# A change to a kernel

A Trainium2 kernel in Tile for eight cores. Each change is traced through the code before it is run; then its result is given, and at the end why.

## The inputs

From the reference program:

~~~python
kernel_name = 'mk_xattn_ffn_d1_seqx_r4_301bf4'
~~~

The reference program's inputs, by name, type and shape, before any split over the cores:

~~~text
x: bfloat16 [4, 512, 512]
ctx_1024: bfloat16 [4, 512, 256]
L0_xattn_Wq: bfloat16 [128, 256]
L0_xattn_bq: bfloat16 [128]
L0_xattn_Wk: bfloat16 [128, 256]
L0_xattn_bk: bfloat16 [128]
L0_ffn_gate_w: bfloat16 [512, 1536]
L0_ffn_up_w: bfloat16 [512, 1536]
L0_ffn_down_w: bfloat16 [1536, 512]
L0_ffn_gate_scale: bfloat16 [1536]
L0_ffn_up_scale: bfloat16 [1536]
L0_ffn_down_scale: bfloat16 [512]
~~~

## The kernel

This version passes the check below.

~~~python
from concourse import mybir
from concourse.masks import make_identity
BF = mybir.dt.bfloat16
F32 = mybir.dt.float32
U16 = mybir.dt.uint16
ALU = mybir.AluOpType
ACTF = mybir.ActivationFunctionType
AX = mybir.AxisListType
ET = mybir.EngineType
GROUPS = [list(range(8))]
def input_shard_spec():
    ab = ("core_a", "core_b")
    return {
        "x": (ab, "hbm", None),
        "ctx_1024": (ab, None, None),
        "L0_ffn_gate_w": (ab, "hbm"),
        "L0_ffn_up_w": (ab, "hbm"),
        "L0_ffn_down_w": (ab, "hbm"),
    }
def kernel(tc, ins, outs):
    nc = tc.nc
    out = outs[0]
    x_d, ctx_d = ins["x"], ins["ctx_1024"]
    gw_d, uw_d, dw_d = ins["L0_ffn_gate_w"], ins["L0_ffn_up_w"], ins["L0_ffn_down_w"]
    v, a, g, pe = nc.vector, nc.scalar, nc.gpsimd, nc.tensor
    with tc.sbuf_pool(name="sb", bufs=1) as sb, tc.psum_pool(name="ps", bufs=1) as ps, tc.manual_schedule(
        engines={ET.PE, ET.DVE, ET.Activation, ET.Pool, ET.SP}
    ):
        def S(shape, dt, name):
            return sb.tile(shape, dt, name=name)
        def P(shape, dt, tag, bufs):
            return ps.tile(shape, dt, tag=tag, bufs=bufs, name="ps_" + tag)
        ctx_sb = S([128, 4, 256], BF, "ctx_sb")
        wqk_sb = S([128, 2, 256], BF, "wqk_sb")
        bqk = S([1, 2, 128], BF, "bqk")
        ones = S([1, 512], BF, "ones")
        rows = S([24, 128], BF, "rows")
        x_sb = S([128, 2, 512], BF, "x_sb")
        gw = S([128, 768], BF, "gw")
        uw = S([128, 768], BF, "uw")
        dw = S([128, 3, 256], BF, "dw")
        dsc = S([128, 512], BF, "dsc")
        ident = S([128, 128], BF, "ident")
        mhalf = S([128, 1], F32, "mhalf")
        warm = S([128, 512], BF, "warm")
        order = [(0, 0), (1, 0), (0, 1), (1, 1), (0, 2), (1, 2), (2, 0), (2, 1), (2, 2)]
        mine = [[S([128, 256], BF, f"m{w}{c}") for c in range(3)] for w in range(3)]
        allw = [[S([128, 8, 256], BF, f"aw{w}{c}") for c in range(3)] for w in range(3)]
        oall = [[S([128, 8, 256], BF, f"oa{j}{h}") for h in range(2)] for j in range(2)]
        ob = [[S([128, 256], BF, f"ob{j}{h}") for h in range(2)] for j in range(2)]
        pieces = [(j, h) for j in range(2) for h in range(2)]
        cc_cm = tc.collective(
            replica_groups=GROUPS,
            sems=13,
            shared_outs=[allw[w][c][:] for w, c in order] + [oall[j][h][:] for j, h in pieces],
        )
        cc = cc_cm.__enter__()
        inc = [0]
        def send(i, dst, src):
            inc[0] = cc.remote_dma_broadcast_einops(dst[:], src[:], remote_sem=cc.sems[i], repeat="R p f -> S p R f")
        def send_w(i):
            w, c = order[i]
            send(i, allw[w][c], mine[w][c])
        ctx_v = ctx_d[0].rearrange("(k p) c -> p k c", p=128)
        rowv = lambda name: ins[name].rearrange("(o d) -> o d", o=1)
        nc.sync.dma_start(out=ctx_sb[:, 0:2, :], in_=ctx_v[:, 0:2, :])
        a.dma_start(out=ctx_sb[:, 2:4, :], in_=ctx_v[:, 2:4, :])
        nc.sync.dma_start(out=wqk_sb[:, 0, :], in_=ins["L0_xattn_Wq"][:, :])
        a.dma_start(out=wqk_sb[:, 1, :], in_=ins["L0_xattn_Wk"][:, :])
        nc.sync.dma_start(out=bqk[:, 0, :], in_=rowv("L0_xattn_bq"))
        a.dma_start(out=bqk[:, 1, :], in_=rowv("L0_xattn_bk"))
        nc.sync.dma_start(out=x_sb[:], in_=x_d[0].rearrange("(j p) n -> p j n", p=128))
        nc.sync.dma_start(out=gw[:], in_=gw_d[:, :])
        nc.sync.dma_start(out=uw[:], in_=uw_d[:, :])
        nc.sync.dma_start(out=dw[:], in_=dw_d.rearrange("(k p) c -> p k c", p=128))
        v.memset(warm[:], 0.0)
        v.memset(ones[:], 1.0)
        make_identity(nc, ident[:])
        g.memset(mhalf[:], -0.5)
        def warmup(n, cols=128, tag="x", bufs=4):
            wps = P([128, 512], F32, tag, bufs)
            for _ in range(n):
                pe.matmul(wps[:, 0:cols], lhsT=warm[:, 0:128], rhs=warm[:, 0:cols], start=True, stop=True)
        warmup(4, 512, "t", 2)
        ex = [S([128, 768], BF, f"ex{w}") for w in range(3)]
        wfull = (gw[:], uw[:], dw[:].rearrange("p k c -> p (k c)"))
        def quant_exp(w, c0, c1):
            cs = slice(c0 * 256, c1 * 256)
            v.tensor_scalar(out=ex[w][:, cs].bitcast(U16), in0=wfull[w][:, cs].bitcast(U16), scalar1=0x7F80, scalar2=None, op0=ALU.bitwise_and)
            v.tensor_scalar(out=ex[w][:, cs], in0=ex[w][:, cs], scalar1=2.0 ** -6, scalar2=24.0, op0=ALU.max, op1=ALU.mult)
        def quant_round(eng, w, c):
            t = sb.tile([128, 256], BF, tag="qt", bufs=3, name="qt")
            e = ex[w][:, c * 256:(c + 1) * 256]
            eng.tensor_tensor(out=t[:], in0=wfull[w][:, c * 256:(c + 1) * 256], in1=e, op=ALU.add)
            eng.tensor_tensor(out=mine[w][c][:], in0=t[:], in1=e, op=ALU.subtract)
        ctxT = S([128, 2, 512], BF, "ctxT")
        for h in range(2):
            p = P([128, 2, 256], BF, "t", 2)
            for nk in range(2):
                for ck in range(2):
                    pe.transpose(p[:, ck, nk * 128:(nk + 1) * 128], ctx_sb[:, 2 * h + nk, ck * 128:(ck + 1) * 128], ident[:])
            (v.tensor_copy if h == 0 else a.copy)(out=ctxT[:, :, h * 256:(h + 1) * 256], in_=p[:])
        wT = S([128, 2, 2, 128], BF, "wT")
        p = P([128, 2, 2, 128], BF, "a", 2)
        for w in range(2):
            for ck in range(2):
                pe.transpose(p[:, w, ck, :], wqk_sb[:, w, ck * 128:(ck + 1) * 128], ident[:])
        v.tensor_copy(out=wT[:], in_=p[:])
        qkT = S([128, 2, 512], BF, "qkT")
        for w in (1, 0):
            p = P([128, 512], F32, "x", 4)
            for ck in range(2):
                pe.matmul(p[:], lhsT=wT[:, w, ck, :], rhs=ctxT[:, ck, :], start=ck == 0, stop=False)
            pe.matmul(p[:], lhsT=bqk[:, w, :], rhs=ones[:], start=False, stop=True)
            (v.tensor_copy if w == 0 else a.copy)(out=qkT[:, w, :], in_=p[:])
        attnT = S([128, 4, 512], BF, "attnT")
        xnT = S([128, 4, 256], BF, "xnT")
        eng_e = {}
        e_s = {}
        def energy(mt):
            p = P([128, 512], F32, *(("a", 2) if mt < 2 else ("x", 4)))
            pe.matmul(p[:], lhsT=qkT[:, 0, mt * 128:(mt + 1) * 128], rhs=qkT[:, 1, :], start=True, stop=True)
            eng_e[mt] = p
        def rowmax(mt):
            nmax = S([128, 1], F32, f"nmax{mt}")
            v.tensor_reduce(out=nmax[:], in_=eng_e[mt][:], axis=AX.X, op=ALU.max, negate=True)
            e = S([128, 512], BF, f"e{mt}")
            ssum = S([128, 1], F32, f"ssum{mt}")
            a.activation(out=e[:], in_=eng_e[mt][:], func=ACTF.Exp, bias=nmax[:], accum_out=ssum[:])
            e_s[mt] = (e, ssum)
        def norm(mt):
            e, ssum = e_s[mt]
            rs = S([128, 1], F32, f"rs{mt}")
            v.reciprocal(out=rs[:], in_=ssum[:])
            en = S([128, 512], BF, f"en{mt}")
            v.tensor_scalar(out=en[:], in0=e[:], scalar1=rs[:], scalar2=None, op0=ALU.mult)
            p = P([128, 4, 128], BF, "t", 2)
            for nk in range(4):
                pe.transpose(p[:, nk, :], en[:, nk * 128:(nk + 1) * 128], ident[:])
            return p
        def evac(mt, p, eng):
            (v.tensor_copy if eng == 0 else a.copy)(out=attnT[:, :, mt * 128:(mt + 1) * 128], in_=p[:])
        x2p = [[None, None], [None, None]]
        def residual(hh):
            for j in range(2):
                x2p[j][hh] = P([128, 256], F32, "x", 4)
                pe.matmul(x2p[j][hh][:], lhsT=ident[:], rhs=x_sb[:, j, hh * 256:(hh + 1) * 256], start=True, stop=False)
        def xm(mt):
            for j in range(2):
                for nk in range(4):
                    pe.matmul(
                        x2p[j][mt // 2][:, (mt % 2) * 128:(mt % 2 + 1) * 128], lhsT=xnT[:, nk, j * 128:(j + 1) * 128],
                        rhs=attnT[:, nk, mt * 128:(mt + 1) * 128], start=False, stop=(mt % 2 == 1 and nk == 3),
                    )
        def stats_rstd(mv, name):
            rstd = S([128, 1], F32, name)
            v.tensor_scalar(out=mv[:, 1:2], in0=mv[:, 1:2], scalar1=1e-5, scalar2=None, op0=ALU.add)
            g.tensor_tensor(out=rstd[:], in0=mv[:, 1:2], in1=mhalf[:], op=ALU.pow)
            return rstd
        st1 = S([128, 2, 6], F32, "st1")
        mv1 = [S([128, 2], F32, f"mv1{j}") for j in range(2)]
        rst1 = []
        xn = S([128, 2, 512], BF, "xn")
        def ln1_stats(j):
            v.bn_stats(out=st1[:, j, :], in_=x_sb[:, j, :])
        def ln1_aggr(j):
            v.bn_aggr(out=mv1[j][:], in_=st1[:, j, :])
            rst1.append(stats_rstd(mv1[j], f"rstd1{j}"))
        def ln1_norm(j):
            v.tensor_scalar(out=xn[:, j, :], in0=x_sb[:, j, :], scalar1=mv1[j][:, 0:1], scalar2=rst1[j][:], op0=ALU.subtract, op1=ALU.mult)
        def xn_T(j):
            p = P([128, 4, 128], BF, "a", 2)
            for nk in range(4):
                pe.transpose(p[:, nk, :], xn[:, j, nk * 128:(nk + 1) * 128], ident[:])
            a.copy(out=xnT[:, :, j * 128:(j + 1) * 128], in_=p[:])
        for mt in range(4):
            energy(mt)
        ln1_stats(0)
        rowmax(0)
        rowmax(1)
        ln1_stats(1)
        ln1_aggr(0)
        ln1_aggr(1)
        pt0 = norm(0)
        rowmax(2)
        quant_exp(0, 0, 1)
        quant_exp(1, 0, 1)
        quant_round(g, 0, 0)
        send_w(0)
        evac(0, pt0, 0)
        pt1 = norm(1)
        ln1_norm(0)
        ln1_norm(1)
        rowmax(3)
        xn_T(0)
        xn_T(1)
        evac(1, pt1, 0)
        pt2 = norm(2)
        quant_round(g, 1, 0)
        send_w(1)
        sdum = S([128, 1], F32, "sdum")
        a.activation(out=sdum[:], in_=mhalf[:], func=ACTF.Silu)
        residual(0)
        xm(0)
        evac(2, pt2, 0)
        pt3 = norm(3)
        xm(1)
        st2 = S([128, 2, 2, 6], F32, "st2")
        mv2 = [S([128, 2], F32, f"mv2{j}") for j in range(2)]
        rst2 = [None, None]
        v.bn_stats(out=st2[:, 0, 0, :], in_=x2p[0][0][:])
        evac(3, pt3, 0)
        residual(1)
        xm(2)
        xm(3)
        v.bn_stats(out=st2[:, 1, 0, :], in_=x2p[1][0][:])
        quant_exp(0, 1, 3)
        quant_round(g, 0, 1)
        send_w(2)
        warmup(6, 128, "a", 2)
        xc = S([128, 2, 512], BF, "xc")
        hs = [slice(0, 256), slice(256, 512)]
        dgl = [S([128, 128], BF, f"dgl{j}") for j in range(2)]
        def ln2_stats(j):
            v.bn_stats(out=st2[:, j, 1, :], in_=x2p[j][1][:])
            v.bn_aggr(out=mv2[j][:], in_=st2[:, j, :, :])
            rst2[j] = stats_rstd(mv2[j], f"rstd2{j}")
        def ln2_diag(j):
            v.tensor_scalar(out=dgl[j][:], in0=ident[:], scalar1=rst2[j][:], scalar2=(-1.0, 1.0)[j], op0=ALU.mult, op1=ALU.mult)
        xlT = S([128, 4, 256], BF, "xlT")
        def ln2_T(j):
            for k2 in range(2):
                p = P([128, 2, 128], F32, ("t", "a")[k2], 2)
                for hk in range(2):
                    pe.matmul(p[:, hk, :], lhsT=xc[:, j, (2 * k2 + hk) * 128:(2 * k2 + hk + 1) * 128], rhs=dgl[j][:], start=True, stop=True)
                (v.tensor_copy if k2 == 0 else a.copy)(out=xlT[:, 2 * k2:2 * k2 + 2, j * 128:(j + 1) * 128], in_=p[:])
        ln2_stats(0)
        ln2_stats(1)
        for hh in range(2):
            a.activation(out=xc[:, 0, hs[hh]], in_=x2p[0][hh][:], func=ACTF.Identity, bias=mv2[0][:, 0:1], scale=-1.0)
        ln2_diag(0)
        for hh in range(2):
            v.tensor_scalar(out=xc[:, 1, hs[hh]], in0=x2p[1][hh][:], scalar1=mv2[1][:, 0:1], scalar2=None, op0=ALU.subtract)
        ln2_diag(1)
        ln2_T(0)
        ln2_T(1)
        g.dma_start(out=rows[0:12, :], in_=ins["L0_ffn_gate_scale"].rearrange("(o d) -> o d", d=128))
        g.dma_start(out=rows[12:24, :], in_=ins["L0_ffn_up_scale"].rearrange("(o d) -> o d", d=128))
        g.dma_start(
            out=dsc[:], in_=ins["L0_ffn_down_scale"].rearrange("(o d) -> o d", o=1).broadcast_to([128, 512])
        )
        sc = S([128, 24], F32, "sc")
        p = P([128, 24], BF, "t", 2)
        pe.transpose(p[:], rows[:], ident[:24, :24])
        v.tensor_copy(out=sc[:], in_=p[:])
        quant_exp(1, 1, 3)
        quant_round(g, 1, 1)
        send_w(3)
        quant_round(g, 0, 2)
        send_w(4)
        quant_round(g, 1, 2)
        send_w(5)
        x2 = S([128, 2, 512], F32, "x2")
        fT = S([128, 12, 256], BF, "fT")
        its = [it for c in range(3) for it in (2 * c, 2 * c + 1, 6 + 2 * c, 7 + 2 * c)]
        waited = set()
        for n, it in enumerate(its):
            half, c, o = it // 6, (it % 6) // 2, (it % 2) * 128
            for w in (0, 1):
                i = order.index((w, c))
                if i not in waited:
                    waited.add(i)
                    cc.wait_inc(cc.sems[i], inc[0], acquire=[allw[w][c][:]])
            pg = P([128, 256], F32, "a", 2)
            pu = P([128, 256], F32, "t", 2)
            for w, pp in ((0, pg), (1, pu)):
                for hk in range(4):
                    pe.matmul(pp[:], lhsT=allw[w][c][:, hk * 2 + half, o:o + 128], rhs=xlT[:, hk, :], start=hk == 0, stop=hk == 3)
            s = sb.tile([128, 256], BF, tag="s", bufs=3, name="s")
            a.activation(out=s[:], in_=pg[:], func=ACTF.Silu, scale=sc[:, it:it + 1])
            v.scalar_tensor_tensor(out=fT[:, it, :], in0=pu[:], scalar=sc[:, 12 + it:13 + it], in1=s[:], op0=ALU.mult, op1=ALU.mult)
            if n == 0:
                quant_exp(2, 0, 3)
            if n in (1, 2, 3):
                quant_round(v, 2, n - 1)
                send_w(5 + n)
            if n in (4, 5):
                for hh in range(2):
                    v.tensor_copy(out=x2[:, n - 4, hh * 256:(hh + 1) * 256], in_=x2p[n - 4][hh][:])
        for c in range(3):
            cc.wait_inc(cc.sems[6 + c], inc[0], acquire=[allw[2][c][:]])
        for q, (j, h) in enumerate(pieces):
            p = P([128, 256], F32, "x", 4)
            for n, ik in enumerate(its):
                gq, c = ik // 3, ik % 3
                pe.matmul(p[:], lhsT=fT[:, ik, j * 128:(j + 1) * 128], rhs=allw[2][c][:, 2 * gq + h, :], start=n == 0, stop=n == 11)
            t = sb.tile([128, 256], F32, tag="ot", bufs=2, name="ot")
            cs = slice(h * 256, (h + 1) * 256)
            v.tensor_tensor(out=t[:], in0=p[:], in1=dsc[:, cs], op=ALU.mult)
            v.tensor_tensor(out=ob[j][h][:], in0=t[:], in1=x2[:, j, cs], op=ALU.add)
            send(9 + q, oall[j][h], ob[j][h])
        od = out.rearrange("b (s j p) (h c) -> j h p (b s) c", s=2, j=2, h=2)
        for q, (j, h) in enumerate(pieces):
            cc.wait_inc(cc.sems[9 + q], inc[0], acquire=[oall[j][h][:]])
        for q, (j, h) in enumerate(pieces):
            nc.sync.dma_start(out=od[j, h], in_=oall[j][h][:])
        cc_cm.__exit__(None, None, None)
~~~

## The check

Each version is built for the chip and then run in the instruction-level simulator with its race detector on. The run must end, and the outputs must be finite and agree with the reference within bounds. A version can fail by a data race, a semaphore race, a deadlock, NaN or inf, wrong values, a read of memory that it has not written, or a refusal by the build. The simulator fills memory that was never written with NaN and refuses most reads of bytes that still belong to an earlier tile. Tile gives a tile its slot at its first write; tiles of one tag take their slots in the order in which the code first writes them, while other ready work may be reordered; a deadlock over slots is found when the kernel is built.

## Change 1, to the kernel above

~~~diff
--- before.py
+++ after.py
@@ -64,19 +64,21 @@
         ctx_v = ctx_d[0].rearrange("(k p) c -> p k c", p=128)
         rowv = lambda name: ins[name].rearrange("(o d) -> o d", o=1)
         nc.sync.dma_start(out=ctx_sb[:, 0:2, :], in_=ctx_v[:, 0:2, :])
-        a.dma_start(out=ctx_sb[:, 2:4, :], in_=ctx_v[:, 2:4, :])
+        nc.sync.dma_start(out=ctx_sb[:, 2:4, :], in_=ctx_v[:, 2:4, :])
+        nc.sync.dma_start(out=wqk_sb[:, 1, :], in_=ins["L0_xattn_Wk"][:, :])
         nc.sync.dma_start(out=wqk_sb[:, 0, :], in_=ins["L0_xattn_Wq"][:, :])
-        a.dma_start(out=wqk_sb[:, 1, :], in_=ins["L0_xattn_Wk"][:, :])
-        nc.sync.dma_start(out=bqk[:, 0, :], in_=rowv("L0_xattn_bq"))
-        a.dma_start(out=bqk[:, 1, :], in_=rowv("L0_xattn_bk"))
         nc.sync.dma_start(out=x_sb[:], in_=x_d[0].rearrange("(j p) n -> p j n", p=128))
         nc.sync.dma_start(out=gw[:], in_=gw_d[:, :])
         nc.sync.dma_start(out=uw[:], in_=uw_d[:, :])
         nc.sync.dma_start(out=dw[:], in_=dw_d.rearrange("(k p) c -> p k c", p=128))
+        g.dma_start(out=bqk[:, 1, :], in_=rowv("L0_xattn_bk"))
         v.memset(warm[:], 0.0)
         v.memset(ones[:], 1.0)
         make_identity(nc, ident[:])
+        g.dma_start(out=bqk[:, 0, :], in_=rowv("L0_xattn_bq"))
         g.memset(mhalf[:], -0.5)
+        edum = S([1, 1], F32, "edum")
+        a.activation(out=edum[:], in_=warm[0:1, 0:1], func=ACTF.Exp)
         def warmup(n, cols=128, tag="x", bufs=4):
             wps = P([128, 512], F32, tag, bufs)
             for _ in range(n):
@@ -106,6 +108,7 @@
             for ck in range(2):
                 pe.transpose(p[:, w, ck, :], wqk_sb[:, w, ck * 128:(ck + 1) * 128], ident[:])
         v.tensor_copy(out=wT[:], in_=p[:])
+        warmup(2, 256)
         qkT = S([128, 2, 512], BF, "qkT")
         for w in (1, 0):
             p = P([128, 512], F32, "x", 4)
@@ -154,8 +157,7 @@
                     )
         def stats_rstd(mv, name):
             rstd = S([128, 1], F32, name)
-            v.tensor_scalar(out=mv[:, 1:2], in0=mv[:, 1:2], scalar1=1e-5, scalar2=None, op0=ALU.add)
-            g.tensor_tensor(out=rstd[:], in0=mv[:, 1:2], in1=mhalf[:], op=ALU.pow)
+            g.scalar_tensor_tensor(out=rstd[:], in0=mv[:, 1:2], scalar=1e-5, in1=mhalf[:], op0=ALU.add, op1=ALU.pow)
             return rstd
         st1 = S([128, 2, 6], F32, "st1")
         mv1 = [S([128, 2], F32, f"mv1{j}") for j in range(2)]
@@ -167,14 +169,17 @@
             v.bn_aggr(out=mv1[j][:], in_=st1[:, j, :])
             rst1.append(stats_rstd(mv1[j], f"rstd1{j}"))
         def ln1_norm(j):
-            v.tensor_scalar(out=xn[:, j, :], in0=x_sb[:, j, :], scalar1=mv1[j][:, 0:1], scalar2=rst1[j][:], op0=ALU.subtract, op1=ALU.mult)
+            g.tensor_scalar(out=xn[:, j, :], in0=x_sb[:, j, :], scalar1=mv1[j][:, 0:1], scalar2=rst1[j][:], op0=ALU.subtract, op1=ALU.mult)
         def xn_T(j):
             p = P([128, 4, 128], BF, "a", 2)
             for nk in range(4):
                 pe.transpose(p[:, nk, :], xn[:, j, nk * 128:(nk + 1) * 128], ident[:])
             a.copy(out=xnT[:, :, j * 128:(j + 1) * 128], in_=p[:])
+        def keep(n):
+            warmup(n, 256, "x", 4)
         for mt in range(4):
             energy(mt)
+        keep(2)
         ln1_stats(0)
         rowmax(0)
         rowmax(1)
@@ -182,27 +187,29 @@
         ln1_aggr(0)
         ln1_aggr(1)
         pt0 = norm(0)
+        evac(0, pt0, 1)
         rowmax(2)
+        keep(3)
         quant_exp(0, 0, 1)
+        quant_round(g, 0, 0)
+        ln1_norm(0)
+        send_w(0)
+        pt1 = norm(1)
+        evac(1, pt1, 1)
+        rowmax(3)
+        keep(3)
         quant_exp(1, 0, 1)
-        quant_round(g, 0, 0)
-        send_w(0)
-        evac(0, pt0, 0)
-        pt1 = norm(1)
-        ln1_norm(0)
+        pt2 = norm(2)
         ln1_norm(1)
-        rowmax(3)
         xn_T(0)
         xn_T(1)
-        evac(1, pt1, 0)
-        pt2 = norm(2)
+        evac(2, pt2, 0)
         quant_round(g, 1, 0)
         send_w(1)
         sdum = S([128, 1], F32, "sdum")
         a.activation(out=sdum[:], in_=mhalf[:], func=ACTF.Silu)
         residual(0)
         xm(0)
-        evac(2, pt2, 0)
         pt3 = norm(3)
         xm(1)
         st2 = S([128, 2, 2, 6], F32, "st2")
@@ -214,10 +221,7 @@
         xm(2)
         xm(3)
         v.bn_stats(out=st2[:, 1, 0, :], in_=x2p[1][0][:])
-        quant_exp(0, 1, 3)
-        quant_round(g, 0, 1)
-        send_w(2)
-        warmup(6, 128, "a", 2)
+        warmup(6, 256, "a", 2)
         xc = S([128, 2, 512], BF, "xc")
         hs = [slice(0, 256), slice(256, 512)]
         dgl = [S([128, 128], BF, f"dgl{j}") for j in range(2)]
@@ -253,7 +257,10 @@
         p = P([128, 24], BF, "t", 2)
         pe.transpose(p[:], rows[:], ident[:24, :24])
         v.tensor_copy(out=sc[:], in_=p[:])
+        quant_exp(0, 1, 3)
         quant_exp(1, 1, 3)
+        quant_round(g, 0, 1)
+        send_w(2)
         quant_round(g, 1, 1)
         send_w(3)
         quant_round(g, 0, 2)
@@ -274,8 +281,15 @@
             pg = P([128, 256], F32, "a", 2)
             pu = P([128, 256], F32, "t", 2)
             for w, pp in ((0, pg), (1, pu)):
-                for hk in range(4):
-                    pe.matmul(pp[:], lhsT=allw[w][c][:, hk * 2 + half, o:o + 128], rhs=xlT[:, hk, :], start=hk == 0, stop=hk == 3)
+                if n:
+                    for hk in range(4):
+                        pe.matmul(pp[:], lhsT=allw[w][c][:, hk * 2 + half, o:o + 128], rhs=xlT[:, hk, :], start=hk == 0, stop=hk == 3)
+            if n == 0:
+                for j in range(2):
+                    for w, pp in ((0, pg), (1, pu)):
+                        ts = slice(j * 128, (j + 1) * 128)
+                        for hk in range(4):
+                            pe.matmul(pp[:, ts], lhsT=allw[w][c][:, hk * 2 + half, o:o + 128], rhs=xlT[:, hk, ts], start=hk == 0, stop=hk == 3)
             s = sb.tile([128, 256], BF, tag="s", bufs=3, name="s")
             a.activation(out=s[:], in_=pg[:], func=ACTF.Silu, scale=sc[:, it:it + 1])
             v.scalar_tensor_tensor(out=fT[:, it, :], in0=pu[:], scalar=sc[:, 12 + it:13 + it], in1=s[:], op0=ALU.mult, op1=ALU.mult)
~~~

### Trace

1. The diff, hunk by hunk.
- Loads: `ctx_sb` second half and `wqk_sb` move to `nc.sync`; both `bqk` rows move to `g`; new `edum` [1,1] F32 is written by an Exp on ACT reading `warm[0:1, 0:1]`.
- `warmup(2, 256)` before `qkT`: one more PSUM tile of tag "x" (4 slots).
- `stats_rstd`: the DVE add and Pool pow become one `g.scalar_tensor_tensor` on `mv`, `mhalf`, `rstd`.
- `ln1_norm` moves from DVE to Pool. `keep(n)` allocates an "x" tile; it is called with 2, 3, 3.
- Attention order: evacs 0 and 1 on ACT, evac 2 earlier, norms, quantisers and `ln1_norm` reordered.
- `quant_exp(0, 1, 3)`, `quant_round(g, 0, 1)`, `send_w(2)` move after the `sc` copy; the "a" warmup widens from 128 to 256 columns.
- For n == 0 the gate and up products are split into token halves `ts`.

2. Loads. Do the first readers still have a writer? `ctx_sb[:, 0:2]` and `[:, 2:4]` are both written, `wqk_sb` rows 0 and 1 both, `bqk[:, 0]` and `bqk[:, 1]` both, with the same source APs as before. Moving a copy to another issuing engine changes no destination byte. The Trainium skill's DMA page says two DMAs on one queue are not ordered in completion; here no load reads another's bytes, and the consumers' waits are Tile's to emit. The `bqk` loads have no transpose, so Pool may issue them.

3. `edum`. `v.memset(warm[:], 0.0)` precedes the activation in the code, and one BF element at partition 0 is read: exp(0) = 1, finite. Nobody reads `edum`. Its growth is one small tile. Closed.

4. Tag "x", since three kinds of new tiles enter it. First writes in order: #0 `warmup(2, 256)`, #1 qkT w=1, #2 qkT w=0, #3 energy(2), #4 energy(3), #5 keep(2), #6 keep(3), #7 keep(3), #8 and #9 `residual(0)`, #10 and #11 `residual(1)`, #12 to #15 the output pieces. With four slots, each new tile beyond the fourth needs the slot of some earlier tile that has been released.
- #4 can take the slot of #0, whose only accessors are two earlier matmuls.
- #5 can take the slot of #1, evacuated by `a.copy`; #6 that of #2, evacuated by `v.tensor_copy`; energy already depends on both.
- #7 can take the slot of #5, a keep tile that only PE touches.
- #8 to #11 together need all four slots, those of #3, #4, #6 and #7: #3 is read in `rowmax(2)`, #4 in `rowmax(3)`, and only PE touches the keep tiles.
- #12 to #15 need the `x2p` tiles, last read by the x2 copies at n = 4, 5, before the pieces.

5. Could a wait of #7 on the slot of energy(2) close a cycle? PE order: energies, keep(2), pt0 transposes, keep #6, pt1 transposes, keep #7, pt2 transposes. ACT order: exp0, exp1, evac 0, exp2, evac 1, exp3. DVE order: nmax0, nmax1, aggregates, rs0/en0, nmax2, ex0, rs1/en1, nmax3, ex1, rs2/en2. If keep #7 waited on exp2, exp2 waits on nmax2 and, in the queue, on evac 0, which waits on the pt0 transposes, which wait on en0, which waits on exp0. pt1 needs en1, which needs exp1, ahead of evac 0. exp3 sits behind evac 1, which needs pt1 ahead of keep #7 on PE. Every edge points to something earlier in code order, so the chain ends.

6. Tags "t" and "a". "t": warmup #0, ctxT #1 and #2, pt0 #3, pt1 #4, pt2 #5, pt3 #6. pt2 needs pt0 evacuated: `evac(0, pt0, 1)` precedes. pt3 needs pt1: `evac(1, pt1, 1)` precedes. The LN2 tile then needs pt2, read by `evac(2, pt2, 0)`. "a": wT #0, energy(0) #1, energy(1) #2, xn_T #3 and #4, warmup #5. #3 needs rowmax(0), #4 needs rowmax(1), #5 needs the `a.copy` of #3. All come earlier. A 256-column F32 warmup is 1 KiB, inside a bank.

7. `stats_rstd`. Is the formula kept? (in0 op0 scalar) op1 in1 gives (var + 1e-5) ** -0.5, the former value. `mv[:, 1:2]` no longer has epsilon written back; does another reader need it? The later reads are `mv1[j][:, 0:1]` and `mv2[j][:, 0:1]`, the means. All operands are F32 SBUF [128,1], and `mhalf` is memset earlier on Pool. Legality on Pool: no PSUM operand, and pow already runs there through `tensor_tensor`. The Trainium skill does not say whether this two-op form with pow is accepted there, so a small build risk stays open.

8. `ln1_norm` on Pool: `x_sb` BF in, `xn` BF out, two [128,1] F32 pointer scalars of one dtype, all SBUF. The scalar `rst1[j]` comes from a preceding Pool instruction. The skill's GPSIMD page warns that consecutive Pool instructions are no barrier between cores when one reads partitions another core wrote; here each partition reads only its own rstd and mean, and the tracked dependency also gets a Tile wait. `ln1_norm(0)` and `ln1_norm(1)` both precede the `xn_T` calls that read them.

9. Other moved reads. `attnT` columns of mt = 0, 1, 2 are written by evacs before `xm(0)`, `xm(1)`, `xm(2)`; evac 3 precedes `residual(1)`. `quant_exp(1, 0, 1)` still precedes `quant_round(g, 1, 0)`, and `quant_exp(0, 1, 3)` precedes `quant_round(g, 0, 1)` and the later `quant_round(g, 0, 2)`. No `ex` slice is read unwritten.

10. Sends and waits. The send order by index stays 0, 1, 2, 3, 4, 5, then 6, 7, 8, then 9 to 12: thirteen of thirteen semaphores, each with one send and one wait at `inc[0]`. `send_w(2)` comes later but before the it-loop's wait on i = 2. All cores run the same program, so on every core each send stands before its wait in the code. "qt" keeps three slots, each tile read by the subtract just after its write.

11. The n == 0 split. Does the second `start` spoil a first half? For `pg`: columns 0:128 get hk 0..3, then `pu` in its own bank, then `pg[:, 128:256]` with start at hk = 0. The skill's PSUM page says this clears the bank's written bits but not data. The first half is already complete, so no later matmul adds to it, and both halves are readable. `ts` covers 0:128 and 128:256 of `xlT`, whose columns per j come from `ln2_T(j)`. For n = 1 to 11, `if n` keeps the old products; at the last trip, n = 11, `it` is 11 and it is unsplit. Neither ACT nor DVE reads until both groups are traced.

12. Weighing. Even a wait of keep #7 on the slot of energy(2) would close on `rowmax(2)` standing ahead of `keep(3)`. The riskiest new value path is the split product, closed by each half finishing before the next `start`. What remains is the builder's acceptance of the Pool `scalar_tensor_tensor` with pow, against which nothing printed speaks. The forecast is that the version passes.

Verdict before the run: it passes the check (chance of passing: 83 in 100).

### Result

The version was refused by the build.

~~~text
ValueError: I-236: Engine Pool is invalid for TensorScalarPtr instruction. Must be DVE. A scalar_tensor_tensor runs only on the Vector engine (DVE), and the compiler refuses the program. Use nc.vector.scalar_tensor_tensor
~~~

## Trying a fix

The message says that engine Pool is invalid for a `TensorScalarPtr` instruction made by a scalar_tensor_tensor, which only the Vector engine runs. The change folded the DVE epsilon add and the Pool pow of `stats_rstd` into `g.scalar_tensor_tensor`, the only such call on `g`; the helper is called four times, by `ln1_aggr` and `ln2_stats`. The other scalar_tensor_tensor, which writes `fT`, is already on `v`. Step 7 left this form open as a build risk and did not settle it. A repair that keeps the offload has to supply (var + 1e-5) ** -0.5 in forms that Pool takes, without giving the add back to DVE. A Pool `tensor_scalar` with an immediate for the add, followed by the `tensor_tensor` pow of the passing kernel, does that. Moving the fused call to `v` would undo the offload and put the pow on an engine where no printed version ran it.

~~~diff
--- before.py
+++ after.py
@@ -158,5 +158,6 @@
         def stats_rstd(mv, name):
             rstd = S([128, 1], F32, name)
-            g.scalar_tensor_tensor(out=rstd[:], in0=mv[:, 1:2], scalar=1e-5, in1=mhalf[:], op0=ALU.add, op1=ALU.pow)
+            g.tensor_scalar(out=mv[:, 1:2], in0=mv[:, 1:2], scalar1=1e-5, scalar2=None, op0=ALU.add)
+            g.tensor_tensor(out=rstd[:], in0=mv[:, 1:2], in1=mhalf[:], op=ALU.pow)
             return rstd
         st1 = S([128, 2, 6], F32, "st1")
~~~

No scalar_tensor_tensor is left on Pool, and the pow is the form that already passed. The add writes the variance in place, each partition for itself, and the tracked dependency orders the pow behind it. No tile or slot is added. The main risk is a refusal that the first one hid: `ln1_norm` is now a Pool `tensor_scalar` with two pointer scalars, and the message's instruction name could cover it, though its second sentence limits it to scalar_tensor_tensor. Passing is more likely. Chance of passing: 77 in 100.

The patched version passed the check.

The run confirms that Pool accepts the immediate `tensor_scalar` add beside the `tensor_tensor` pow, and `ln1_norm` with its two pointer scalars as well; the patched version was not run on a chip. The patch cures the fault for the check. It gives up the fusion: each `stats_rstd` call issues two Pool instructions, and `mv[:, 1:2]` is written back again. The add could also stand on `v`, as before the change.

## Why change 1 failed

The rule that decides the case is that a `scalar_tensor_tensor` is bound to the Vector engine by its instruction form, whatever the ALU operations in it. It comes from the build's message. Shapes, dtypes and memory play no part. Before the change these lines were protected because Pool was given only the plain `tensor_tensor` pow, while the epsilon add was a DVE `tensor_scalar`.

On a chip. The build refuses this version, so no program exists and nothing reaches a chip.

The trace in hindsight. Step 7 went wrong. It wrote "Legality on Pool: no PSUM operand, and pow already runs there through `tensor_tensor`", and so took one instruction's acceptance of pow as evidence for another instruction. It did leave "a small build risk" open, but step 12 then wrote "against which nothing printed speaks" and forecast a pass.

What the print offered was a hint: the only `scalar_tensor_tensor` in the passing kernel is on `v`, while the pow on Pool there is a `g.tensor_tensor`. That hint does not state the refusal, but someone who knows the builder's engine rule finds it from the changed line alone.

The slot counts of steps 4 to 6, the split of step 11 and the thirteen semaphores of step 10 recount correctly, and the patched version keeps those lines.

To carry over. When a change moves an instruction to another engine or fuses ops into a new one, check that the resulting instruction itself is allowed on the chosen engine. By the message `scalar_tensor_tensor` is DVE only, whatever ALU ops Pool accepts in `tensor_tensor`.
